# A change to a kernel

A Trainium2 kernel in raw Bass. Each change is traced through the code before it is run; then its result is given, and at the end why.

## The inputs

The reference program's inputs, by name, type and shape:

~~~text
x: float32 [16, 128, 256]
ctx_1024: float32 [16, 128, 128]
fside_BxSx2_0: float32 [16, 128, 2]
L0_attn_Wi: float32 [256, 256]
L0_attn_Wf: float32 [256, 256]
L0_attn_Wg: float32 [256, 256]
L0_attn_Wo: float32 [256, 256]
L0_attn_g_norm_weight: float32 [256]
L0_xattn_Wq: float32 [256, 256]
L0_xattn_Wkv: float32 [128, 512]
L0_xattn_Wout: float32 [256, 256]
L0_xattn_bout: float32 [256]
L0_ffn_w_gate: float32 [1024, 256]
L0_ffn_w_up: float32 [1024, 256]
L0_ffn_w_down: float32 [256, 1024]
~~~

## The kernel

This version passes the check below. Parts that the changes do not touch are left out, as marked.

~~~python
from contextlib import ExitStack
import concourse.bass as bass
from concourse import mybir
ALU = mybir.AluOpType
ACT = mybir.ActivationFunctionType
AX = mybir.AxisListType
F32 = mybir.dt.float32
F16 = mybir.dt.float16
P = 128
EPS = 1e-5
QMAX = 127.0
ROUND = 1536.0
def wait(eng, sem, value):
    if isinstance(value, int) and value <= 0:
        return
    eng.wait_ge(sem, value)
class Pipeline:
    def __init__(self, n, stages, unroll, first):
        self.n, self.stages, self.unroll, self.first = n, stages, unroll, first
    def at(self, step, s, only=None, **more):
        step(s % self.unroll, *[s - k if 0 <= s - k < self.n and (only is None or k in only) else None
                                for k in range(self.stages)], **more)
    def loop(self, eng, step):
        with eng.Fori(self.first, self.n // self.unroll) as turn:
            for u in range(self.unroll):
                step(u, *[turn * self.unroll + (u - k) for k in range(self.stages)])
def mixer_layer(nc, ctx, res, x, weights, gnw, B, S, D):
    G = 2
    NG = B // G
    DC = D // P
    GP = G * DC
    X, QS, region_w, region_g, ident, ident16, ones, K, psum, psum16, WqS, boutS, wmean = res
    ROOT = D ** -0.5
    I_, F_, G_, O_ = range(4)
    def sb(name, shape, dt=F32):
        return ctx.enter_context(nc.sbuf_tensor(name, shape, dt))
    def sem(name):
        return ctx.enter_context(nc.semaphore(name))
    n_w = 4 * DC * D
    W = region_w[:, 0:n_w].rearrange("p (n c d) -> p n c d", n=4, c=DC)
    Wlow = region_w[:, n_w:n_w + n_w // 2].bitcast(F16).rearrange("p (n c d) -> p n c d", n=4, c=DC)
    Wter = sb("Wter", [P, 4, DC, D], F16)
    WT = sb("WT", [P, DC, 4, D], F16)
# ... lines 44 to 48 left out
    junk = sb("junk", [P, 3, G, D], F16)
# ... lines 50 to 52 left out
    U = sb("U", [P, G, D], F16); XT = sb("XT", [P, G, DC, P], F16)
# ... lines 54 to 60 left out
    UO = sb("UO", [P, G, D], F16); OT = sb("OT", [P, G, DC, P], F16)
    Y = X; X1 = X
# ... lines 63 to 90 left out
    def span(t):
        return slice(t * G, (t + 1) * G) if isinstance(t, int) else bass.ds(t * G, G)
    def one(t, b):
        return slice(t * G + b, t * G + b + 1) if isinstance(t, int) else bass.ds(t * G + b, 1)
# ... lines 95 to 98 left out
    def loads(sp):
        for n, w in enumerate(weights):
            sp.dma_start(W[:, n], w.rearrange("(c p) d -> p c d", p=P)).then_inc(w_in[n], 16)
        sp.dma_start(gn[:], gnw.rearrange("(c p) -> p c", p=P), allow_slow_non_contiguous=True).then_inc(gn_in, 16)
        for n in range(4):
            sp.dma_start(X[:, 4 * n:4 * n + 4, :],
# ... lines 105 to 151 left out
    def scalar(act):
# ... lines 153 to 157 left out
        def step(_, f, m, b, c, d, e):
# ... lines 159 to 175 left out
            if e is not None:
                act.wait_ge(q_done, e + 1)
                act.activation(flat(QS[:, span(e), :]), flat(ps_y), ACT.Copy).then_inc(Q_done, 1)
            if m is not None:
                act.activation(flat(GG[:, span(m), :]), flat(ps_g), ACT.Copy)
# ... lines 181 to 194 left out
            if d is not None:
                act.wait_ge(x1T_done, d + 1)
                wait(act, q_done, d)
                act.activation(X1T[:], ps_x1t, ACT.Copy).then_inc(X1T_done, 1)
        return step
    def vector(dve):
# ... lines 201 to 221 left out
        def step(_, f, m, b, c, d, e):
            if f is not None:
                wait(dve, xT_done, f)
                for k in range(G):
                    ins = dve.tensor_scalar(U[:, k], tile(X, f, k), xq[:, one(f, k)], ROUND, ALU.mult, ALU.add)
# ... lines 227 to 251 left out
            if b is not None:
                dve.wait_ge(oo_done, b + 1)
                dve.tensor_reduce(oabs[:, span(b)], GG[:, span(b), :], AX.X, ALU.max,
# ... lines 255 to 282 left out
            if c is not None:
                dve.wait_ge(y_done, c + 1)
                for k in range(G):
                    ins = dve.scalar_tensor_tensor(out=tile(Y, c, k), in0=ps_y[:, k], scalar=do[:, one(c, k)],
                                                   in1=tile(X, c, k), op0=ALU.mult, op1=ALU.add,
# ... lines 288 to 383 left out
    def group(n):
        return slice(4 * n, 4 * n + 4)
    def x_squares(act, n):
        act.wait_ge(x_in[n], 16)
        for b in range(4 * n, 4 * n + 4):
            ins = act.activation(GG[:, b, :], X[:, b, :], ACT.Square, scale=ROOT, accum_out=xsq[:, b:b + 1])
# ... lines 390 to 396 left out
    def x_scales(dve, n):
        g, s = group(n), 5 * n
        dve.wait_ge(x_in[n], 16)
        dve.tensor_reduce(xabs[:, g], X[:, g, :], AX.X, ALU.max, apply_absolute_value=True).then_inc(xscale_done, 1)
# ... lines 401 to 414 left out
    return dict(x_squares=x_squares, x_rms=x_rms, x_scales=x_scales, loads=loads, gpsimd=gpsimd, scalar=scalar, vector=vector, tensor=tensor,
                steps=Pipeline(NG, 6, 1, 5), NG=NG, Q_done=Q_done, x1_done=x1_done, uo_done=uo_done,
# ... lines 417 to 426 left out
def attention_tables(nc, ctx, res, ctx_in, pos, Wq, Wkv, Wout, bout, B, S, D, HD):
    WqS, WkvS, WoutS, boutS, qcos, qsin, kcos, ksin, exp_scale, region_t = res
    PD = pos.shape[2]
    NF = HD // PD // 2
    A = B * PD * NF
    CD = ctx_in.shape[2]
    def sb(name, shape, dt=F32):
        return ctx.enter_context(nc.sbuf_tensor(name, shape, dt))
    def sem(name):
        return ctx.enter_context(nc.semaphore(name))
    ctx_all = region_t[:].rearrange("p (b d) -> p b d", b=B)
    pos_all = sb("pos_all", [P, B * PD])
    big = sb("big", [P, 3]); bigall = sb("bigall", [P, 3])
    sg = sb("sg", [P, 8])
# ... lines 441 to 447 stand in the diff
    def load_positions(sp):
        sp.dma_start(pos_all[:].rearrange("p (b a) -> p b a", a=PD), pos.rearrange("b s a -> s b a")).then_inc(pos_in, 16)
    def loads(sp):
        sp.dma_start(WqS[:], Wq.rearrange("(c p) d -> p c d", p=P)).then_inc(attn_in, 16)
# ... lines 452 to 458 stand in the diff
    def angles(dve):
        dve.wait_ge(pos_in, 16)
        view = arg[:, 0].rearrange("p (k f) -> p k f", f=NF)
        for f in range(NF):
            dve.tensor_scalar(view[:, :, f], pos_all[:], float(ROPE_BASE ** (-f / NF)), None,
                              ALU.mult).then_inc(step_done, 1)
        dve.wait_ge(step_done, NF)
# ... lines 466 to 469 left out
        dve.tensor_scalar(turns_i[:], turns[:], -ROUND32, None, ALU.add).then_inc(step_done, 1)
        dve.wait_ge(step_done, NF + 3)
        dve.scalar_tensor_tensor(out=arg1[:], in0=turns_i[:], scalar=-TWO_PI_HI, in1=arg[:], op0=ALU.mult,
                                 op1=ALU.add).then_inc(step_done, 1)
        dve.wait_ge(step_done, NF + 4)
        dve.scalar_tensor_tensor(out=arg2[:], in0=turns_i[:], scalar=TWO_PI_HI - TWO_PI, in1=arg1[:], op0=ALU.mult,
                                 op1=ALU.add).then_inc(step_done, 1)
# ... lines 477 to 483 stand in the diff
        dve.wait_ge(bigall_done, 1)
        dve.tensor_scalar(sg[:, 0:1], bigall[:, 0:1], D / QK_TOP, 1e-30, ALU.mult, ALU.max)
        dve.scalar_tensor_tensor(out=sg[:, 1:2], in0=bigall[:, 1:2], scalar=CD / QK_TOP, in1=bigall[:, 2:3],
                                 op0=ALU.mult, op1=ALU.mult).then_inc(step_done, 1)
        dve.wait_ge(step_done, NF + 6)
        dve.tensor_scalar(sg[:, 2:3], sg[:, 1:2], 1e-30, None, ALU.max).then_inc(step_done, 1)
        dve.wait_ge(step_done, NF + 7)
        dve.scalar_tensor_tensor(out=exp_scale[:], in0=sg[:, 0:1], scalar=float(HD) ** -0.5, in1=sg[:, 2:3],
# ... lines 492 to 498 left out
        for f, cos, sin in ((3, qcos, qsin), (4, kcos, ksin)):
            dve.tensor_scalar(cos[:], sc[:, 1], sg[:, f:f + 1], None, ALU.mult)
            pairs = sin[:].rearrange("p (a e) -> p a e", e=2)
            dve.tensor_scalar(pairs[:, :, 0], sc[:, 0], sg[:, f + 2:f + 3], None, ALU.mult)
            ins = dve.tensor_scalar(pairs[:, :, 1], sc[:, 0], sg[:, f:f + 1], None, ALU.mult)
        ins.then_inc(tables_done, 1)
    def scalar(act):
# ... lines 506 to 512 stand in the diff
    R = P // 4
    NT = H // 4
    NCH = 4
    HC = H // NCH
    NA = HD // 2
    NB = 4
    def sb(name, shape, dt=F32):
        return ctx.enter_context(nc.sbuf_tensor(name, shape, dt))
    def sem(name):
        return ctx.enter_context(nc.semaphore(name))
    CS = [sb(f"CS{i}", [P, P]) for i in range(2)]
    CT = sb("CT", [P, P])
    KS = sb("KS", [P, D])
    V = [region_g[:, i * H * R:(i + 1) * H * R].rearrange("p (h r) -> p h r", r=R) for i in range(NB)]
# ... lines 527 to 549 stand in the diff
    AT_done = sem("AT_done"); aT_done = sem("aT_done"); ATT_done = sem("ATT_done"); y_done = sem("y2_done")
    Y_done = sem("Y2_done"); mean_done = sem("mean2_done"); var_done = sem("var2_done"); t1_done = sem("t12_done")
    rstd_done = sem("rstd2_done")
    ps_L = psum[:, 0:2, :].rearrange("p b (h k) -> p b h k", k=P)
    ps_P = psum[:, 2:4, :].rearrange("p b (h k) -> p b h k", k=P)
    ps_T = psum16[:, 4, :].rearrange("p (t k) -> p t k", k=P)
    ps_m = psum16[0:H, 4, 0:P]
    ps_kv = psum[:, 5, :]
    ps_c = psum[:, 5, 0:P]
    ps_v = psum[:, 6, :].rearrange("p (n q) -> p n q", q=P)
    ps_po = psum[:, 7, :]
    ps_heads = psum[:, 7, :].rearrange("p (h r) -> p h r", r=R // 2)
    ps_at = psum[:, 7, 0:D].rearrange("p (c q) -> p c q", q=P)
# ... lines 563 to 568 stand in the diff
                i = ph % 2
                wait(sp, cT_done, t0 - 1)
                sp.dma_start(CS[i][:], ctx_in[t0]).then_inc(c_in[i], 16)
            if t3 is not None:
                i = (ph - 3) % NB
                sp.wait_ge(MT_done, t3 + 1)
                for j in range(4):
                    sp.dma_start(QT[i][R * j + 3 * HD:R * j + 3 * HD + 1, :, :],
                                 MT[NT * j:NT * j + NT, :]).then_inc(shift_in, 16)
        return step
    def gpsimd(pool):
# ... lines 580 to 582 left out
        nc.gpsimd.memset(KA[:], 0.0).then_inc(filled, 1)
        pool.wait_ge(filled, 1)
        nc.gpsimd.memset(KA[:, :, 3 * HD:3 * HD + 1], SHIFT_ROW).then_inc(filled, 1)
# ... lines 586 to 594 left out
        def step(ph, t0, t1_, t2, t3, t4, t5):
            if t0 is not None:
                wait(pool, q2_done, t0)
                rotate(QS[:, t0, :], qcos, qsin, t0, rqA, rqB, RQ, rq_prod, rq_done)
# ... lines 599 to 607 left out
            if t0 is not None:
                pool.wait_ge(k1_done, t0 + 1)
                wait(pool, kT_done, t0)
                nc.gpsimd.tensor_tensor(KA[:, :, HD:2 * HD], RK[:].rearrange("p (h d) -> p h d", d=HD),
                                        KA[:, :, 0:HD], ALU.subtract).then_inc(k2_done, 1)
# ... lines 613 to 617 left out
            if t0 is not None:
                pool.wait_ge(q1_done, t0 + 1)
                wait(pool, qT_done, t0)
                nc.gpsimd.tensor_tensor(QA[:, :, 2 * HD:3 * HD], RQ[:].rearrange("p (h d) -> p h d", d=HD),
                                        QA[:, :, 0:HD], ALU.subtract).then_inc(q2_done, 1)
        return step
    def scalar(act):
        def step(ph, t0, t1_, t2, t3, t4, t5, after_exp=None):
            def exp(t, c):
                if t is None:
                    return
                act.wait_ge(LT_done, NCH * t + c + 1)
                wait(act, pv_done, NCH * t + c - 1)
                act.activation(PB[c % 2][:], ps_P, ACT.Exp, scale=exp_scale[:, 0:1]).then_inc(exp_done, 1)
            if t0 is not None:
                act.wait_ge(cT_done, t0 + 1)
                wait(act, kv_done, t0)
                act.activation(CT[:], ps_c, ACT.Copy).then_inc(CT_done, 1)
            exp(t4, 2)
# ... lines 637 to 645 stand in the diff
                wait(act, rk_prod, t0)
                act.activation(KS[:], ps_kv[:, 0:D], ACT.Copy).then_inc(K_done, 1)
            if t4 is not None:
                act.wait_ge(pv_done, NCH * t4 + NCH)
                wait(act, poT_done, t4)
                act.activation(PO[:], ps_v, ACT.Copy).then_inc(PO_done, 1)
            if after_exp is not None:
# ... lines 653 to 662 stand in the diff
                wait(act, var_done, t5)
                act.activation(junk[:], Y[:, t5, :], ACT.Square, bias=nmean_r[:, col(t5)], scale=D ** -0.5,
                               accum_out=yvar[:, col(t5)]).then_inc(var_done, 1)
            if t4 is not None:
                act.wait_ge(aT_done, t4 + 1)
                wait(act, y_done, t4)
                act.activation(ATT[:], ps_at, ACT.Copy).then_inc(ATT_done, 1)
            exp(t3, 1)
        return step
    def vector(dve):
        dve.wait_ge(filled, 2)
        def step(ph, t0, t1_, t2, t3, t4, t5):
            def rowmax(c):
                if t2 is None:
                    return
# ... lines 678 to 693 stand in the diff
                wait(dve, AT_done, t4)
                dve.reciprocal(rs[:], ps_heads[:, :, HD]).then_inc(rs_done, 1)
            if t4 is not None:
                dve.wait_ge(rs_done, t4 + 1)
                wait(dve, aT_done, t4)
                dve.tensor_tensor(AT[:], ps_heads[:, :, 0:HD], rs[:].unsqueeze(2).broadcast_to([P, H, HD]),
                                  ALU.mult).then_inc(AT_done, 1)
            if t1_ is not None:
                dve.wait_ge(qT_done, t1_ + 1)
                dve.tensor_copy(QT[(ph - 1) % NB][:], ps_T).then_inc(QT_done, 1)
            rowmax(3)
            if t0 is not None:
                dve.wait_ge(rk_done, t0 + 1)
                wait(dve, kT_done, t0)
                ka = KA[:].rearrange("p h (r d) -> p h r d", d=HD)
                dve.tensor_copy(ka[:, :, 0:3:2], RK[:].rearrange("p (h d) -> p h d", d=HD).unsqueeze(2)
                                .broadcast_to([P, H, 2, HD])).then_inc(k1_done, 1)
            if t2 is not None:
                dve.wait_ge(max_done, NCH * t2 + NCH)
                wait(dve, mT_done, t2)
                dve.tensor_scalar(MN[:], M[:], -1.0 / SHIFT_ROW, None, ALU.mult).then_inc(mn_done, 1)
            if t5 is not None:
                dve.wait_ge(rstd_done, t5 + 1)
                dve.tensor_scalar(X2[:, t5, :], Y[:, t5, :], nmean[:, col(t5)], rstd[:, col(t5)], ALU.add,
                                  ALU.mult).then_inc(X2_done, 1)
# ... lines 719 to 722 left out
            if t0 is not None:
                dve.wait_ge(rq_done, t0 + 1)
                wait(dve, qT_done, t0)
                dve.tensor_copy(QA[:, :, 0:2 * HD].rearrange("p h (r d) -> p h r d", r=2),
                                RQ[:].rearrange("p (h d) -> p h d", d=HD).unsqueeze(2).broadcast_to([P, H, 2, HD])).then_inc(q1_done, 1)
            if t2 is not None:
                dve.wait_ge(mT_done, t2 + 1)
                wait(dve, shift_in, 64 * t2)
                dve.tensor_copy(MT[:], ps_m).then_inc(MT_done, 1)
        return step
    def tensor(pe):
        def step(ph, t0, t1_, t2, t3, t4, t5, after_exp=None):
            def logits(c):
                if t2 is None:
                    return
# ... lines 738 to 749 stand in the diff
                    return
                i = (ph - lag) % NB
# ... lines 752 to 761 stand in the diff
                    return
                if c == 0:
                    pe.wait_ge(V_done, t + 1)
                    wait(pe, PO_done, t)
                pe.wait_ge(exp_done, NCH * t + c + 1)
                for e in range(2):
                    for g in range(4):
                        h = HC * c + 2 * g + e
                        ins = pe.matmul(ps_v[R * g:R * g + R, c], V[(ph - lag) % NB][:, h],
                                        PB[c % 2][:, g // 2, 2 * (g % 2) + e],
                                        start=(e == 0), stop=(e == 1), tile_position=(0, R * g))
                ins.then_inc(pv_done, 1)
            logits(0)
            if t0 is not None:
                pe.wait_ge(c_in[ph % 2], 16 * (t0 // 2 + 1) if isinstance(t0, int) else (t0 + 2 - ph % 2) * 8)
                wait(pe, V_done, t0)
                pe.transpose(ps_c, CS[ph % 2][:], ident[:]).then_inc(cT_done, 1)
            logitsT(t4, 4, 2)
            values(t4, 4, 1)
            if t1_ is not None:
                pe.wait_ge(k2_done, t1_ + 1)
                wait(pe, MT_done, t1_ - 1)
                ka = KA[:].rearrange("p h r -> p (h r)")
                for n in range(NT):
                    ins = pe.transpose(ps_T[:, n], ka[:, n * P:(n + 1) * P], ident16[:])
                ins.then_inc(kT_done, 1)
# ... lines 788 to 790 left out
            if t0 is not None:
                pe.wait_ge(CT_done, t0 + 1)
                pe.matmul(ps_kv, CT[:], WkvS[:], start=True, stop=True).then_inc(kv_done, 1)
            logits(2)
            values(t4, 4, 3)
            if after_exp is not None:
                after_exp()
# ... lines 798 to 805 stand in the diff
                ins.then_inc(qT_done, 1)
            if t4 is not None:
                pe.wait_ge(PO_done, t4 + 1)
                wait(pe, Y_done, t4)
                for n in range(NCH):
                    ins = pe.transpose(ps_po[:, n * P:(n + 1) * P], PO[:, n], ident[:])
                ins.then_inc(poT_done, 1)
# ... lines 813 to 821 left out
            if t4 is not None:
                pe.wait_ge(ATT_done, t4 + 1)
                for n in range(DC):
                    ins = pe.matmul(ps_y, ATT[:, n], WoutS[:, n], start=(n == 0), stop=(n == DC - 1))
                ins.then_inc(y_done, 1)
            if t2 is not None:
                pe.wait_ge(mn_done, t2 + 1)
                if t1_ is not None:
                    pe.wait_ge(QT_done, t1_ + 1)
                pe.transpose(ps_m, MN[:].rearrange("p j t -> p (j t)"), ident16[:]).then_inc(mT_done, 1)
        return step
    def fill_values(pool, i):
# ... lines 834 to 845 stand in the diff
    DC, IC = D // P, I // P
    n_w = 3
    size = IC * D
    NT = 2 * n_w
    def sb(name, shape, dt=F32):
        return ctx.enter_context(nc.sbuf_tensor(name, shape, dt))
    def sem(name):
        return ctx.enter_context(nc.semaphore(name))
    raw = region_k[:, 0:n_w * size].rearrange("p (n k) -> p n k", n=n_w)
    low = region_k[:, n_w * size:n_w * size + size // 2].bitcast(F16)
    ter = region_w[:, 0:n_w * size // 2].bitcast(F16).rearrange("p (n k) -> p n k", n=n_w)
    wabs = sb("fwabs", [P, n_w]); thr = sb("fthr", [P, n_w]); nthr = sb("fnthr", [P, n_w])
    w_in = [sem(f"fw_in{n}") for n in range(n_w)]
    abs_done = sem("abs_done"); tot_done = sem("tot_done"); mean_done = sem("fmean_done"); thr_done = sem("fthr_done")
    low_done = sem("low_done"); ter_done = sem("ter_done"); T_done = sem("T_done"); WT_done = sem("fWT_done")
    WT2_done = sem("fWT2_done")
    ps_t = [psum16[:, 2 + b % 2, :] for b in range(NT)]
    ps_tot = psum[:, 7, 0:n_w]
    def loads(sp):
        for n, w in enumerate((w_gate, w_up, w_down)):
            sp.dma_start(raw[:, n].rearrange("p (c d) -> p c d", c=w.shape[0] // P),
# ... lines 867 to 871 left out
    def total(pe):
        pe.wait_ge(abs_done, n_w)
        pe.matmul(ps_tot, ones[:], wabs[:], start=True, stop=True).then_inc(tot_done, 1)
        pe.wait_ge(mean_done, 1)
    def thresholds(dve):
        dve.wait_ge(tot_done, 1)
        dve.tensor_scalar(wmean[:, 4:4 + n_w], ps_tot, 1.0 / (D * I), EPS, ALU.mult, ALU.add).then_inc(mean_done, 1)
        dve.wait_ge(mean_done, 1)
        dve.tensor_scalar(thr[:], wmean[:, 4:4 + n_w], 0.5, None, ALU.mult)
        dve.tensor_scalar(nthr[:], wmean[:, 4:4 + n_w], -0.5, None, ALU.mult).then_inc(thr_done, 1)
        dve.wait_ge(thr_done, 1)
    def ternary(dve, n):
        wait(dve, ter_done, n)
        dve.tensor_scalar(low, raw[:, n], nthr[:, n:n + 1], None, ALU.is_lt).then_inc(low_done, 1)
        dve.wait_ge(low_done, n + 1)
        dve.scalar_tensor_tensor(out=ter[:, n], in0=raw[:, n], scalar=thr[:, n:n + 1], in1=low,
                                 op0=ALU.is_gt, op1=ALU.subtract).then_inc(ter_done, 1)
    def transposes(pe, n):
        pe.wait_ge(ter_done, n_w)
# ... lines 891 to 904 left out
    def second_bank(act, n):
        act.wait_ge(T_done, 2 * n + 2)
        act.activation(FW[:, 2 * n + 1], ps_t[1], ACT.Copy).then_inc(WT2_done, 1)
    return dict(loads=loads, magnitudes=magnitudes, total=total, thresholds=thresholds, ternary=ternary,
                transposes=transposes, first_bank=first_bank, second_bank=second_bank, n_w=n_w,
                ter_done=ter_done, WT_done=WT_done, WT2_done=WT2_done)
def ffn_layer(nc, ctx, res, out, B, S, D, I):
    X2, region_q, region_g, FW, ident16, K, wmean, psum, psum16 = res
    DC, IC = D // P, I // P
# ... lines 914 to 917 left out
    def sb(name, shape, dt=F32):
        return ctx.enter_context(nc.sbuf_tensor(name, shape, dt))
    def sem(name):
        return ctx.enter_context(nc.semaphore(name))
# ... lines 922 to 924 left out
    U = sb("FU", [P, D], F16); XT = sb("FXT", [P, DC, P], F16)
    SG = region_q[:, 0:I]
    HH = region_q[:, I:3 * I].rearrange("p (b i) -> p b i", b=2)
    UH = region_q[:, 3 * I:3 * I + I // 2].bitcast(F16)
    HT = region_g[:, I:2 * I].bitcast(F16).rearrange("p (b c q) -> p b c q", b=2, q=P)
# ... lines 930 to 934 left out
    junk = region_g[:, 0:D // 2].bitcast(F16)
# ... lines 936 to 948 left out
    def col(t):
        return slice(t, t + 1) if isinstance(t, int) else bass.ds(t, 1)
    def half(n):
        return slice(n * HI, n * HI + HI)
    def sync(sp):
        with sp.Fori(0, B) as t:
            sp.wait_ge(out_done, t + 1)
            sp.dma_start(out[t], OUT[:, t, :]).then_inc(stored, 16)
        sp.wait_ge(stored, 16 * B)
    def gpsimd(pool):
        def step(ph, t0_, t1_, t2, t3, t4, t5, t6):
            if t2 is not None:
                n = 4 * t2
                pool.wait_ge(habs_done, t2 + 1)
                nc.gpsimd.tensor_tensor(t0[:, 0:1], habs[:, col(t2)], us[:, col(t2)], ALU.mult).then_inc(chain, 1)
# ... lines 964 to 969 left out
                nc.gpsimd.tensor_tensor(hs[:, col(t2)], t0[:, 2:3], wmean[:, DOWN:DOWN + 1], ALU.mult)
                pool.wait_ge(chain, n + 4)
                nc.gpsimd.tensor_tensor(hq[:, col(t2)], t0[:, 3:4], us[:, col(t2)], ALU.mult).then_inc(hscale_done, 1)
# ... lines 973 to 983 left out
    def scalar(act):
        def step(ph, t0_, t1_, t2, t3, t4, t5, t6):
            if t1_ is not None:
                for n in range(2):
                    act.wait_ge(gate_done[n], t1_ + 1)
                    wait(act, hh_done[n], t1_)
                    act.activation(SG[:, half(n)], ps_gate[n], ACT.Silu,
# ... lines 991 to 996 left out
            if t3 is not None:
                act.wait_ge(hT_done, t3 + 1)
                wait(act, y_done, t3 - 1)
                act.activation(HT[:, (ph + 1) % 2], ps_hT, ACT.Copy, bias=-ROUND).then_inc(HT_done, 1)
            if t2 is not None:
                act.wait_ge(hscale_done, t2 + 1)
                wait(act, hT_done, t2)
                act.activation(UH[:], HH[:, ph], ACT.Copy, bias=ROUND, scale=hq[:, col(t2)]).then_inc(uh_done, 1)
        return step
    def vector(dve):
        def step(ph, t0_, t1_, t2, t3, t4, t5, t6):
# ... lines 1008 to 1014 left out
            if t1_ is not None:
                hh = HH[:, (ph + 1) % 2]
                for n in range(2):
# ... lines 1018 to 1020 left out
                    dve.tensor_tensor(hh[:, half(n)], SG[:, half(n)], ps_up[n], ALU.mult).then_inc(hh_done[n], 1)
# ... lines 1022 to 1026 left out
            if t1_ is not None:
                for n in range(2):
                    dve.wait_ge(hh_done[n], t1_ + 1)
                dve.tensor_reduce(habs[:, col(t1_)], hh, AX.X, ALU.max,
# ... lines 1031 to 1036 left out
    def tensor(pe):
        def step(ph, t0_, t1_, t2, t3, t4, t5, t6):
            if t1_ is not None:
                pe.wait_ge(XT_done, t1_ + 1)
                for n in range(2):
                    for psx, w, free, done in ((ps_gate, gateT, sg_done, gate_done), (ps_up, upT, hh_done, up_done)):
                        wait(pe, free[n], t1_)
                        for c in range(DC):
                            ins = pe.matmul(psx[n], XT[:, c], w[c][:, half(n)], start=(c == 0), stop=(c == DC - 1))
# ... lines 1046 to 1058 left out
            if t4 is not None:
                pe.wait_ge(HT_done, t4 + 1)
                wait(pe, Y_done, t4)
                for c in range(IC):
                    ins = pe.matmul(ps_y, HT[:, ph, c], downT[:, c], start=(c == 0), stop=(c == IC - 1))
                ins.then_inc(y_done, 1)
        return step
    def scales(dve, group, lo, hi):
        t = slice(lo, hi)
        dve.tensor_reduce(xabs[:, t], X2[:, t, :], AX.X, ALU.max, apply_absolute_value=True).then_inc(scales_done, 1)
# ... lines 1069 to 1076 left out
    return dict(sync=sync, gpsimd=gpsimd, scalar=scalar, vector=vector, tensor=tensor, scales=scales,
                steps=Pipeline(B, 7, 2, 3))
# ... lines 1079 to 1086 left out
def decoder_layer(nc, x, ctx_in, pos, Wi, Wf, Wg, Wo, gnw, Wq, Wkv, Wout, bout, w_gate, w_up, w_down, out):
    B, S, D = x.shape
    H = 32
    HD = D // H
    I = w_gate.shape[0]
    assert S == P and ctx_in.shape[2] == P
    with ExitStack() as ctx:
        def sb(name, shape, dt=F32):
            return ctx.enter_context(nc.sbuf_tensor(name, shape, dt))
        DC = D // P
        X = sb("X", [P, B, D])
        region_q = sb("region_q", [P, B * D])
        region_k = sb("region_k", [P, 3 * 2 * I + I])
# ... lines 1100 to 1102 left out
        QS = region_q[:].rearrange("p (b d) -> p b d", b=B)
        ident = sb("ident", [P, P]); ident16 = sb("ident16", [P, P], F16); ones = sb("ones", [P, P])
        K = Constants(sb, B)
        wmean = sb("wmean", [P, 8])
        WqS = sb("WqS", [P, DC, D]); WkvS = sb("WkvS", [P, 2 * D]); WoutS = sb("WoutS", [P, DC, D])
        boutS = sb("boutS", [P, D])
        qcos = sb("qcos", [P, B * HD // 2]); qsin = sb("qsin", [P, B * HD]); kcos = sb("kcos", [P, B * HD // 2])
        ksin = sb("ksin", [P, B * HD]); exp_scale = sb("exp_scale", [P, 1])
        FW = sb("FW", [P, 6, I], F16)
        psum = ctx.enter_context(nc.psum_tensor("psum", [P, 8, 512], F32))
        psum16 = psum[:].bitcast(F16)
        tables = attention_tables(nc, ctx, (WqS, WkvS, WoutS, boutS, qcos, qsin, kcos, ksin, exp_scale, region_t),
                                  ctx_in, pos, Wq, Wkv, Wout, bout, B, S, D, HD)
        mixer = mixer_layer(nc, ctx, (X, QS, region_w, region_g, ident, ident16, ones, K, psum, psum16, WqS, boutS,
                                      wmean), x, (Wi, Wf, Wg, Wo), gnw, B, S, D)
        attn = attention_layer(nc, ctx, (X, QS, region_k, region_g, region_t, ident, ident16, K, psum, psum16, WkvS,
                                         WoutS, qcos, qsin, kcos, ksin, exp_scale), ctx_in, B, S, D, H, HD)
        ffw = ffn_weights(nc, ctx, (FW, region_k, region_w, ident16, ones, wmean, psum, psum16), w_gate, w_up, w_down,
                          D, I)
        ffn = ffn_layer(nc, ctx, (X, region_q, region_g, FW, ident16, K, wmean, psum, psum16), out, B, S, D, I)
# ... lines 1123 to 1127 left out
        F_LOOP = ffn["steps"].first * ffn["steps"].unroll
        F_ALL = B + ffn["steps"].stages - 1
        LAST_EXP = A_ALL - BESIDE + 1
        NG, NCH = mixer["NG"], attn["NCH"]
        with nc.Block() as block:
            @block.sync
            def _(sp):
                tables["load_positions"](sp)
# ... lines 1136 to 1141 stand in the diff
                attn["steps"].loop(sp, step)
                for s in range(A_END, A_ALL):
                    attn["steps"].at(step, s)
                ffn["sync"](sp)
            @block.gpsimd
# ... lines 1147 to 1153 stand in the diff
                    if s == 0:
                        mixer["x_rms"](pool, 1)
                    if s == 1:
                        mixer["x_rms"](pool, 2)
                    if s == 2:
                        mixer["x_rms"](pool, 3)
# ... lines 1160 to 1166 stand in the diff
                    attn["fill_values"](pool, k)
                mixer["steps"].at(mix, M_END)
                for k in range(BESIDE):
                    mixer["steps"].at(mix, M_END + 1 + k)
                    if k < 2:
                        pool.wait_ge(mixer["uo_done"], 2 * (k + 2) + 2 if k == 0 else NG)
                        attn["fill_values"](pool, k + 2)
                    if k == 0:
# ... lines 1175 to 1182 stand in the diff
                attn["steps"].loop(pool, att)
                feed = ffn["gpsimd"](pool)
                for s in range(A_END, A_ALL):
                    attn["steps"].at(att, s)
                    if s >= A_ALL - BESIDE:
                        ffn["steps"].at(feed, s - (A_ALL - BESIDE))
                for s in range(BESIDE, F_LOOP):
                    ffn["steps"].at(feed, s)
# ... lines 1191 to 1194 left out
            def _(act):
                act.preload_act_table_set("silu_and_others")
                mix = mixer["scalar"](act)
                tables["scalar"](act)
                mixer["x_squares"](act, 0)
                for s in range(mixer["steps"].first):
# ... lines 1201 to 1207 left out
                    if s < 2:
                        ffw["magnitudes"](act, s)
                    if s == 1:
                        ffw["magnitudes"](act, 2)
                mixer["steps"].loop(act, mix)
                mixer["steps"].at(mix, M_END)
                act.preload_act_table_set("exp_and_others")
                att = attn["scalar"](act)
# ... lines 1216 to 1227 stand in the diff
                feed = ffn["scalar"](act)
                def silu_table():
                    act.preload_act_table_set("silu_and_others")
                for s in range(A_END, A_ALL):
                    attn["steps"].at(att, s, after_exp=silu_table if s == LAST_EXP else None)
                    if s == LAST_EXP:
                        act.wait_ge(attn["rq_done"], B)
                    if s >= A_ALL - BESIDE:
# ... lines 1236 to 1242 left out
            def _(dve):
                tables["angles"](dve)
                mix = mixer["vector"](dve)
                for s in range(mixer["steps"].first):
# ... lines 1247 to 1253 left out
                    if s == 1:
                        tables["factors"](dve)
                    if s == 2:
                        ffw["thresholds"](dve)
                    if s == 3:
                        ffw["ternary"](dve, 0)
                    if s == 4:
                        ffw["ternary"](dve, 1)
                        ffw["ternary"](dve, 2)
                mixer["steps"].loop(dve, mix)
                mixer["steps"].at(mix, M_END)
                att = attn["vector"](dve)
# ... lines 1266 to 1275 stand in the diff
                feed = ffn["vector"](dve)
                for s in range(A_END, A_ALL):
                    attn["steps"].at(att, s)
                    if s >= A_ALL - BESIDE:
                        dve.wait_ge(attn["rq_done"], B)
                        ffn["steps"].at(feed, s - (A_ALL - BESIDE))
                    if s == A_END + 1:
                        dve.wait_ge(attn["X2_done"], 1 * B // 4)
                        ffn["scales"](dve, 0, 0 * B // 4, 1 * B // 4)
                    if s == A_END + 2:
                        dve.wait_ge(attn["X2_done"], 3 * B // 4)
                        ffn["scales"](dve, 1, 1 * B // 4, 3 * B // 4)
                dve.wait_ge(attn["X2_done"], 4 * B // 4)
# ... lines 1289 to 1291 left out
                ffn["steps"].loop(dve, feed)
                for s in range(B, F_ALL):
                    ffn["steps"].at(feed, s)
            @block.tensor
            def _(pe):
                mix = mixer["tensor"](pe)
                for s in range(mixer["steps"].first):
                    mixer["steps"].at(mix, s)
# ... lines 1300 to 1306 stand in the diff
                banks = mixer["banks_read"]
                pe.wait_ge(banks["i"], NG)
                pe.wait_ge(banks["g"], NG)
                for k in range(BESIDE):
                    mixer["steps"].at(mix, M_END + 1 + k)
                    ffw["transposes"](pe, k)
                    if k == 0:
                        pe.wait_ge(banks["ni"], NG)
# ... lines 1315 to 1317 left out
                        pe.wait_ge(banks["xT"], NG)
                        pe.wait_ge(banks["oT"], NG)
                    attn["steps"].at(att, k)
                mixer["steps"].at(mix, M_END + 1 + BESIDE)
                pe.wait_ge(ffw["WT_done"], ffw["n_w"])
                pe.wait_ge(ffw["WT2_done"], ffw["n_w"])
                pe.wait_ge(banks["h"], NG)
# ... lines 1325 to 1330 stand in the diff
                feed = ffn["tensor"](pe)
                GATE_UP = 1
                def gate_up():
                    pe.wait_ge(attn["max_done"], NCH * B)
                    pe.wait_ge(attn["exp_done"], NCH * B)
                    ffn["steps"].at(feed, GATE_UP, only=(GATE_UP,))
                for s in range(A_END, A_ALL):
                    attn["steps"].at(att, s, after_exp=gate_up if s == LAST_EXP else None)
                    if s == A_ALL - BESIDE:
                        pe.wait_ge(attn["MT_done"], B)
                    if s == A_ALL - BESIDE + 2:
                        pe.wait_ge(attn["V_done"], B)
# ... lines 1343 to 1369 left out
~~~

## The check

Each version is built for the chip and then run in the instruction-level simulator with its race detector on. The run must end, and the outputs must be finite and agree with the reference within bounds. A version can fail by a data race, a semaphore race, a deadlock, NaN or inf, wrong values, a read of memory that it has not written, or a refusal by the build. The simulator fills memory that was never written with NaN and refuses most reads of bytes that still belong to an earlier tile.

## Change 1, to the kernel above

~~~diff
--- before.py
+++ after.py
@@ -441,7 +441,7 @@
     arg = sb("arg", [P, 2, A]); turns = sb("turns", [P, 2, A]); turns_i = sb("turns_i", [P, 2, A])
     arg1 = sb("arg1", [P, 2, A]); arg2 = sb("arg2", [P, 2, A]); arg3 = sb("arg3", [P, 2, A])
     sc = sb("sc", [P, 2, A])
-    attn_in = sem("attn_in"); pos_in = sem("pos_in")
+    attn_in = sem("attn_in"); out_in = sem("out_in"); pos_in = sem("pos_in")
     big_done = sem("big_done"); bigall_done = sem("bigall_done"); step_done = sem("step_done")
     arg_done = sem("arg_done"); sin_done = sem("sin_done")
     tables_done = sem("tables_done")
@@ -452,7 +452,11 @@
         sp.dma_start(boutS[:], bout.rearrange("(a d) -> a d", a=1).broadcast_to([P, D])).then_inc(attn_in, 16)
         sp.dma_start(WkvS[:], Wkv).then_inc(attn_in, 16)
         sp.dma_start(ctx_all[:], ctx_in.rearrange("b s d -> s b d")).then_inc(attn_in, 16)
-        sp.dma_start(WoutS[:], Wout.rearrange("(c p) d -> p c d", p=P)).then_inc(attn_in, 16)
+    def load_out(sp):
+        for k in range(4):
+            for i in range(4):
+                at, head = HD * (4 * k + i), HD * (4 * i + k)
+                sp.dma_start(WoutS[at:at + HD], Wout.rearrange("(c p) d -> p c d", p=P)[head:head + HD]).then_inc(out_in, 16)
     def gpsimd(pool):
         pool.wait_ge(big_done, 3)
         nc.gpsimd.partition_all_reduce(bigall[:], big[:], P, bass.bass_isa.ReduceOp.max).then_inc(bigall_done, 1)
@@ -477,7 +481,7 @@
         dve.wait_ge(step_done, NF + 5)
         dve.tensor_scalar(arg3[:], arg2[:], PI_BELOW, -PI_BELOW, ALU.min, ALU.max).then_inc(arg_done, 1)
     def factors(dve):
-        dve.wait_ge(attn_in, 5 * 16)
+        dve.wait_ge(attn_in, 4 * 16)
         dve.tensor_reduce(big[:, 0:1], WqS[:], AX.XY, ALU.max, apply_absolute_value=True).then_inc(big_done, 1)
         dve.tensor_reduce(big[:, 1:2], WkvS[:, 0:D], AX.X, ALU.max, apply_absolute_value=True).then_inc(big_done, 1)
         dve.tensor_reduce(big[:, 2:3], ctx_all[:], AX.XY, ALU.max, apply_absolute_value=True).then_inc(big_done, 1)
@@ -506,7 +510,7 @@
         act.wait_ge(arg_done, 1)
         act.activation(sc[:], arg3[:], ACT.Sin).then_inc(sin_done, 1)
     return dict(load_positions=load_positions, loads=loads, gpsimd=gpsimd, angles=angles, factors=factors,
-                scalar=scalar, tables_done=tables_done, attn_in=attn_in)
+                scalar=scalar, tables_done=tables_done, attn_in=attn_in, load_out=load_out, out_in=out_in)
 def attention_layer(nc, ctx, res, ctx_in, B, S, D, H, HD):
     X1, QS, region_k, region_g, region_t, ident, ident16, K, psum, psum16, WkvS, WoutS, qcos, qsin, kcos, ksin, exp_scale = res
     DC = D // P
@@ -527,23 +531,22 @@
     rqA = sb("rqA", [P, D]); rqB = sb("rqB", [P, D]); rkA = sb("rkA", [P, D]); rkB = sb("rkB", [P, D])
     RQ = sb("RQ", [P, D]); RK = sb("RK", [P, D])
     QA = sb("QA", [P, H, R], F16); KA = sb("KA", [P, H, R], F16)
-    nq, nk = NT * P // 2, NT * 4 * P // 2
+    nq = NT * P // 2
     QT = [region_t[:, i * nq:(i + 1) * nq].bitcast(F16).rearrange("p (n q) -> p n q", q=P) for i in range(NB)]
-    kt_space = [sb(f"kt{i}", [P, nk])[:] for i in range(NB - 1)] + [region_k[:, 0:nk]]
-    KT = [space.bitcast(F16).rearrange("p (n j q) -> p n j q", j=4, q=P) for space in kt_space]
+    KT = [sb(f"kt{i}", [P, NT, P], F16) for i in range(NB)]
     M = sb("M", [P, 4, NT]); MN = sb("MN", [P, 4, NT], F16); MT = sb("MT", [H, P], F16)
     PB = [sb(f"PB{i}", [P, 2, HC // 2, P]) for i in range(2)]
     PO = sb("PO", [P, NCH, P]); rs = sb("rs", [P, H]); AT = sb("AT", [P, H, HD]); ATT = sb("ATT", [P, DC, P])
     Y = X1; X2 = X1
     ysum = sb("y2sum", [P, B]); nmean = sb("n2mean", [P, B]); yvar = sb("y2var", [P, B])
     rstd = sb("r2std", [P, B]); nmean_r = sb("n2mean_r", [P, B]); t1 = sb("t12", [P, 1]); junk = sb("junk2", [P, D], F16)
-    filled = sem("filled"); V_filled = sem("V_filled"); KT_filled = sem("KT_filled"); X2_done = sem("X2_done")
+    filled = sem("filled"); V_filled = sem("V_filled"); X2_done = sem("X2_done")
     c_in = [sem(f"c_in{i}") for i in range(2)]
     cT_done = sem("cT_done"); CT_done = sem("CT_done"); kv_done = sem("kv_done"); K_done = sem("K_done"); V_done = sem("V_done")
     rq_prod = sem("rq_prod"); rq_done = sem("rq_done"); rk_prod = sem("rk_prod"); rk_done = sem("rk_done")
     q1_done = sem("q1_done"); k1_done = sem("k1_done"); q2_done = sem("q2_done"); k2_done = sem("k2_done")
     kT_done = sem("kT_done"); qT_done = sem("qT_done"); QT_done = sem("QT_done")
-    KT_low_done = sem("KT_low_done"); KT_high_done = sem("KT_high_done")
+    KT_done = sem("KT_done")
     L_done = sem("L_done"); max_done = sem("max_done"); mn_done = sem("mn_done"); mT_done = sem("mT_done")
     MT_done = sem("MT_done"); shift_in = sem("shift_in"); LT_done = sem("LT_done"); exp_done = sem("exp_done")
     pv_done = sem("pv_done"); PO_done = sem("PO_done"); poT_done = sem("poT_done"); rs_done = sem("rs_done")
@@ -563,6 +566,8 @@
     ps_y = psum[:, 7, 0:D]
     def col(t):
         return slice(t, t + 1) if isinstance(t, int) else bass.ds(t, 1)
+    def slots(c):
+        return 4 * (c // 2), 2 * (c % 2)
     def sync(sp):
         def step(ph, t0, t1_, t2, t3, t4, t5):
             if t0 is not None:
@@ -637,9 +642,7 @@
             if t1_ is not None:
                 act.wait_ge(kT_done, t1_ + 1)
                 wait(act, LT_done, NCH * (t1_ - 3))
-                for j in range(2, 4):
-                    ins = act.activation(KT[(ph - 1) % NB][R * j:R * j + R, :, j], ps_T[R * j:R * j + R], ACT.Copy)
-                ins.then_inc(KT_high_done, 1)
+                act.activation(KT[(ph - 1) % NB][:], ps_T, ACT.Copy).then_inc(KT_done, 1)
             exp(t4, 3)
             if t0 is not None:
                 act.wait_ge(kv_done, t0 + 1)
@@ -653,10 +656,14 @@
                 after_exp()
             if t0 is not None:
                 vt = V[ph][:].rearrange("p (g e) r -> p g (e r)", e=2)
-                vs = ps_kv[:, D:2 * D].rearrange("p (g e d) -> p g e d", e=2, d=HD)
+                vs = ps_kv[:, D:2 * D].rearrange("p (h d) -> p h d", d=HD)
+                vs = vs.rearrange("p (a g e k) d -> p a k g e d", a=2, e=2, k=4)
+                pairs = vt.rearrange("p (a k g) r -> p a k g r", a=2, k=4)
                 wait(act, pv_done, NCH * (t0 - 3))
-                act.activation(vt[:, :, 0:HD], vs[:, :, 0], ACT.Copy)
-                act.activation(vt[:, :, R + R // 2:R + R // 2 + HD], vs[:, :, 1], ACT.Copy).then_inc(V_done, 1)
+                for half in range(2):
+                    act.activation(pairs[:, half, :, :, 0:HD], vs[:, half, :, :, 0], ACT.Copy)
+                    ins = act.activation(pairs[:, half, :, :, R + R // 2:R + R // 2 + HD], vs[:, half, :, :, 1], ACT.Copy)
+                ins.then_inc(V_done, 1)
             exp(t3, 0)
             if t5 is not None:
                 act.wait_ge(mean_done, t5 + 1)
@@ -678,16 +685,10 @@
                 dve.wait_ge(L_done, NCH * t2 + c + 1)
                 if c == 0:
                     wait(dve, mn_done, t2)
-                dve.tensor_reduce(M[:, :, 2 * c:2 * c + 2].rearrange("p j n -> p n j"), ps_L, AX.X,
-                                  ALU.max).then_inc(max_done, 1)
+                n, j = slots(c)
+                dve.tensor_reduce(M[:, j:j + 2, n:n + 4], ps_L, AX.X, ALU.max).then_inc(max_done, 1)
             rowmax(0)
             rowmax(1)
-            if t1_ is not None:
-                dve.wait_ge(kT_done, t1_ + 1)
-                wait(dve, LT_done, NCH * (t1_ - 3))
-                for j in range(2):
-                    ins = dve.tensor_copy(KT[(ph - 1) % NB][R * j:R * j + R, :, j], ps_T[R * j:R * j + R])
-                ins.then_inc(KT_low_done, 1)
             rowmax(2)
             if t4 is not None:
                 dve.wait_ge(poT_done, t4 + 1)
@@ -738,12 +739,14 @@
                 i = (ph - 2) % NB
                 if c == 0:
                     pe.wait_ge(QT_done, t2 + 1)
-                    pe.wait_ge(KT_low_done, t2 + 1)
-                    pe.wait_ge(KT_high_done, t2 + 1)
+                    pe.wait_ge(KT_done, t2 + 1)
                 wait(pe, max_done, NCH * t2 + c)
-                for b in range(2):
-                    n = 2 * c + b
-                    ins = pe.matmul(ps_L[:, b], QT[i][:, n], KT[i][:, n], start=True, stop=True)
+                n, j = slots(c)
+                for k in range(4):
+                    for b in range(2):
+                        rows = slice(R * (j + b), R * (j + b) + R)
+                        ins = pe.matmul(ps_L[:, b, k], QT[i][rows, n + k], KT[i][rows, n + k], start=True, stop=True,
+                                        tile_position=(R * (j + b), 0))
                 ins.then_inc(L_done, 1)
             def logitsT(t, lag, c):
                 if t is None:
@@ -752,10 +755,12 @@
                 if c == 0:
                     pe.wait_ge(shift_in, 64 * t + 64)
                 wait(pe, exp_done, NCH * t + c)
-                for b in range(2):
-                    for j in range(4):
-                        n = 2 * c + b
-                        ins = pe.matmul(ps_P[:, b, j], KT[i][:, n, j], QT[i][:, n], start=True, stop=True)
+                n, j = slots(c)
+                for k in range(4):
+                    for b in range(2):
+                        rows = slice(R * (j + b), R * (j + b) + R)
+                        ins = pe.matmul(ps_P[:, b, k], KT[i][rows, n + k], QT[i][rows, n + k], start=True, stop=True,
+                                        tile_position=(R * (j + b), 0))
                 ins.then_inc(LT_done, 1)
             def values(t, lag, c):
                 if t is None:
@@ -798,8 +803,7 @@
             logitsT(t3, 3, 0)
             if t1_ is not None:
                 pe.wait_ge(q2_done, t1_ + 1)
-                pe.wait_ge(KT_low_done, t1_ + 1)
-                pe.wait_ge(KT_high_done, t1_ + 1)
+                pe.wait_ge(KT_done, t1_ + 1)
                 qa = QA[:].rearrange("p h r -> p (h r)")
                 for n in range(NT):
                     ins = pe.transpose(ps_T[:, n], qa[:, n * P:(n + 1) * P], ident16[:])
@@ -834,12 +838,8 @@
         nc.gpsimd.memset(V[i], 0.0).then_inc(V_filled, 1)
         pool.wait_ge(V_filled, 2 * i + 1)
         nc.gpsimd.memset(V[i].rearrange("p (g e) r -> p g (e r)", e=2)[:, :, HD:2 * R:R + R // 2], 1.0).then_inc(V_filled, 1)
-    def fill_keys(buffers):
-        for i in buffers:
-            nc.gpsimd.memset(kt_space[i], 0.0).then_inc(KT_filled, 1)
     return dict(sync=sync, gpsimd=gpsimd, scalar=scalar, vector=vector, tensor=tensor, fill_values=fill_values,
-                fill_keys=fill_keys, steps=Pipeline(B, 6, NB, 2), NCH=NCH, V_filled=V_filled,
-                KT_filled=KT_filled, X2_done=X2_done, rq_done=rq_done, MT_done=MT_done, max_done=max_done,
+                steps=Pipeline(B, 6, NB, 2), NCH=NCH, V_filled=V_filled, X2_done=X2_done, rq_done=rq_done, MT_done=MT_done, max_done=max_done,
                 exp_done=exp_done, V_done=V_done, PO_done=PO_done)
 def ffn_weights(nc, ctx, res, w_gate, w_up, w_down, D, I):
     FW, region_k, region_w, ident16, ones, wmean, psum, psum16 = res
@@ -1136,6 +1136,7 @@
                 mixer["loads"](sp)
                 tables["loads"](sp)
                 ffw["loads"](sp)
+                tables["load_out"](sp)
                 step = attn["sync"](sp)
                 for s in range(A_LOOP):
                     attn["steps"].at(step, s)
@@ -1147,7 +1148,6 @@
             def _(pool):
                 mix = mixer["gpsimd"](pool)
                 att = attn["gpsimd"](pool)
-                attn["fill_keys"]((0, 1, 2))
                 mixer["x_rms"](pool, 0)
                 for s in range(mixer["steps"].first):
                     mixer["steps"].at(mix, s)
@@ -1160,7 +1160,7 @@
                     if s == 1:
                         tables["gpsimd"](pool)
                     if s == 2:
-                        pool.wait_ge(tables["attn_in"], 5 * 16)
+                        pool.wait_ge(tables["attn_in"], 4 * 16)
                 mixer["steps"].loop(pool, mix)
                 for k in range(2):
                     pool.wait_ge(mixer["uo_done"], 2 * k + 2)
@@ -1175,8 +1175,6 @@
                         pool.wait_ge(tables["tables_done"], 1)
                     pool.wait_ge(mixer["Q_done"], k // 2 + 1)
                     attn["steps"].at(att, k)
-                pool.wait_ge(ffw["ter_done"], ffw["n_w"])
-                attn["fill_keys"]((3,))
                 pool.wait_ge(mixer["Q_done"], NG)
                 for s in range(BESIDE, A_LOOP):
                     attn["steps"].at(att, s)
@@ -1216,12 +1214,10 @@
                 for k in range(BESIDE):
                     mixer["steps"].at(mix, M_END + 1 + k)
                     act.wait_ge(attn["V_filled"], 2 * k + 2)
-                    act.wait_ge(attn["KT_filled"], 2)
                     attn["steps"].at(att, k)
                     ffw["second_bank"](act, k)
                 mixer["steps"].at(mix, M_END + 1 + BESIDE)
                 act.wait_ge(attn["V_filled"], 2 * BESIDE + 2)
-                act.wait_ge(attn["KT_filled"], 4)
                 for s in range(BESIDE, A_LOOP):
                     attn["steps"].at(att, s)
                 attn["steps"].loop(act, att)
@@ -1266,10 +1262,8 @@
                 for k in range(BESIDE):
                     mixer["steps"].at(mix, M_END + 1 + k)
                     ffw["first_bank"](dve, k)
-                    dve.wait_ge(attn["KT_filled"], 2)
                     attn["steps"].at(att, k)
                 dve.wait_ge(mixer["x1_done"], NG)
-                dve.wait_ge(attn["KT_filled"], 4)
                 for s in range(BESIDE, A_LOOP):
                     attn["steps"].at(att, s)
                 attn["steps"].loop(dve, att)
@@ -1300,7 +1294,7 @@
                     if s == 2:
                         ffw["total"](pe)
                     if s == 3:
-                        pe.wait_ge(tables["attn_in"], 5 * 16)
+                        pe.wait_ge(tables["attn_in"], 4 * 16)
                 mixer["steps"].loop(pe, mix)
                 mixer["steps"].at(mix, M_END)
                 att = attn["tensor"](pe)
@@ -1325,6 +1319,7 @@
                 pe.wait_ge(banks["x1T"], NG)
                 pe.wait_ge(banks["y"], NG)
                 pe.wait_ge(banks["q"], NG)
+                pe.wait_ge(tables["out_in"], 16 * 16)
                 for s in range(BESIDE, A_LOOP):
                     attn["steps"].at(att, s)
                 attn["steps"].loop(pe, att)
~~~

### Trace

1. Hunks in order.
- `attention_tables`: new semaphore `out_in`; `WoutS` leaves `loads` and goes to `load_out`, 16 DMAs with permuted rows; `factors` waits 64 instead of 80.
- `attention_layer`: `KT` becomes four [P, NT, P] F16 tensors; `kt_space`, `KT_filled`, `KT_low_done`, `KT_high_done` go, `KT_done` comes.
- New `slots(c)`.
- Scalar: one copy of `ps_T` (bank 4) into `KT`; the V copies permute heads.
- Vector: `rowmax` writes another part of `M`; the low KT copy and its two waits go.
- Tensor: `logits` (banks 0, 1) and `logitsT` (banks 2, 3) use 32-row tiles; the waits become `KT_done`.
- `fill_keys` and its calls and waits go, with Pool's `ter_done` wait; the `attn_in` waits become 64; the tensor queue waits `out_in` for 256.

2. Sizes. `ps_kv` is a 512-column bank with k and v halves, so D = 256, H = 32, HD = 8, R = 32, NT = 8, DC = 2, NCH = 4, HC = 8. The 16 pieces of 8 rows make 128 partitions.

3. Counts. `loads` keeps `WqS`, `boutS`, `WkvS`, `ctx_all`: four DMAs, 64, which matches every `attn_in` wait, each the full total. `out_in` gets 16 × 16 = 256 and its one wait is 256, so no partial count is relied on. `WoutS` is read at `pe.matmul(ps_y, ATT[:, n], WoutS[:, n]` under t4, so from step 4; the wait stands before `range(BESIDE, A_LOOP)`. `V_filled` reaches 8 and is awaited as `2 * BESIDE + 2`, so BESIDE = 3 and the wait precedes step 4. No printed line blocks `load_out` on the tensor queue, so no cycle shows. Closed.

4. Head placement. `KA` viewed "(h r)" in blocks of 128 puts head 4n+j on partitions 32j..32j+31 of block n, for K and Q alike. `slots`: c=0 gives (0,0), c=1 (0,2), c=2 (4,0), c=3 (4,2). `ps_L[:, b, k]` is head 4(n+k)+j+b. `M[:, j:j+2, n:n+4]` receives [P,2,4] indexed (b,k), hence M[j+b, n+k]; the four chunks tile all of 4 × 8. The shift DMA takes `MT[NT * j:NT * j + NT]` to row 32j+24, which agrees with M's order.

5. Does the V order agree with `PB`? `values` is unchanged: slot 8c+2g+e reads `PB[:, g // 2, 2*(g % 2)+e]`, that is slot 8c+4b+k. With c = 2a+f, slot 16a+8f+4b+k must hold head 16a+4k+2f+b. The V write: `pairs` addresses slot 16a+4k'+2g'+e', and `vs` split "(a g e k)" gives head 16a+8g'+4e'+k'. Put k' = 2f+b and k = 2g'+e': slot 16a+8f+4b+k, head 16a+4k+2f+b. Equal. Example: slot 5 (k'=1, g'=0, e'=1) gets head 5; chunk 0 with b=1, k=1 is head 4·1+0+1 = 5. Slot 2 gets head 8; b=0, k=2 is head 8.

6. Does `WoutS` follow? AT is in slot order: chunk n, partition 8(4k'+i) with i = 2g'+e', head 16n+4i+k'. `load_out` sends rows `HD * (4 * i + k)` of each chunk to `HD * (4 * k + i)`. They match for both c values. V's shapes are [P,4,2,8] on both sides, three free dims; even slots go to 0:8, odd to 16:24, as the ones columns expect.

7. Row tiles and PSUM. The Trainium skill's PSUM page says two TensorE writes from different row tiles into one bank collide. Chunk 0: row tile 0 always writes bank 0 (b=0), row tile 1 always bank 1. Chunk 1 uses row tiles 2 and 3 on the same banks: are they separated? `wait(pe, max_done, NCH * t2 + c)` demands 4·t2+1 first, so chunk 0 has been written and read. `logitsT` has `wait(pe, exp_done, NCH * t + c)` likewise, on banks 2 and 3. Every product is a single start/stop matmul in its own 128 columns, so a cleared bit loses no partial sum. Operands both start at partition 32(j+b), equal to the tile row, and the output starts at 0: legal. The order across row tiles for the last `.then_inc` is covered by the TensorE page: matmuls complete in program order.

8. The removed DVE block held `wait(dve, LT_done, NCH * (t1_ - 3))`, which also guarded the overwrite of `QT[(ph - 1) % NB]`. Is that write now loose? It waits `qT_done` ≥ t1+1. That transpose follows `pe.wait_ge(KT_done, t1_ + 1)`, and Activation signals that after its own `LT_done` wait. For t1 = 4: LT_done ≥ 4 (tile 0's four chunks), then KT_done 5, then qT_done 5, then the QT copy. The shift DMA into that slot was awaited before those `logitsT`. In a middle trip, t1 = 9, the value is 24, tile 5's last chunk; slot 5 % 4 = 9 % 4. For t1 = 15 it is 48, tile 11. Closed by the chain.

9. The removed `kT_done` wait on DVE: the `KA` rewrite keeps its own `wait(dve, kT_done, t0)`. ps_T: the Q transposes wait `KT_done`, so Activation has read bank 4. The next K transposes wait `MT_done` t1−1; for t1=1 that wait is void, but `logits(0)` at t2=0 has already waited `QT_done` 1. No bank overlap appears.

10. KT's bytes. One Activation copy covers all 128 partitions and all 8 blocks; the zero fill is no longer needed, since a row tile contracts only its own 32 rows. Rows 25 to 31 come from `KA`'s memset; QA's fill lies in left-out lines, and its copy into QT is unchanged. Space: before, three tensors of 8 KiB; now four of 2 KiB, so it shrinks.

11. Removed fills: Pool's `ter_done` wait guarded only its write to `region_k`, which attention no longer touches. V fills keep `V_filled`, which Activation still awaits before each V write. The Pool wait on `Q_done` NG remains.

12. Deadlock: Activation's KT copy stands where the high copy stood, between `exp(t4, 2)` and `exp(t4, 3)`, and the tensor queue already waited on that copy in the same step. A DVE dependency disappears; none is added. V's WAR wait, `pv_done` ≥ 4(t0−3), still precedes all four V writes, and V_done rides on the last of a strict FIFO queue.

13. Weighing: the riskiest accesses are the QT overwrite without its own LT wait, closed by `pe.wait_ge(KT_done, t1_ + 1)`, and the head permutation, closed by the `load_out` indices. No fault is found in the printed lines; the forecast is a pass.

Verdict before the run: it passes the check (chance of passing: 90 in 100).

### Result

The version passed the check. It also gave the right result on a Trainium2 chip.

## Why change 1 passed

A near version failed with a semaphore race:

~~~text
SemaphoreRace: The program ends on core 0 but no engine of the core is ordered after these semaphore increments. Wait for each on core 0 before the program ends (a plain Pool drain also waits for Pool's own DMAs):
  semaphore $101 out_in: SP (I-69) (incremented it to 16), SP (I-70) (incremented it to 32), SP (I-71) (incremented it to 48), 12 more, and last SP (I-84) (incremented it to 256)
~~~

From that version to this one:

~~~diff
--- before.py
+++ after.py
@@ -1320,4 +1320,5 @@
                 pe.wait_ge(banks["y"], NG)
                 pe.wait_ge(banks["q"], NG)
+                pe.wait_ge(tables["out_in"], 16 * 16)
                 for s in range(BESIDE, A_LOOP):
                     attn["steps"].at(att, s)
~~~

The new DMA stream is where the version could most easily break. `load_out` issues 16 DMAs on `out_in`; the single `WoutS` load that they replace counted on `attn_in`. The line that keeps it right is `pe.wait_ge(tables["out_in"], 16 * 16)`, placed before `range(BESIDE, A_LOOP)`.

The near version differs only by that line. Its message lists increments from SP (I-69), reaching 16, to SP (I-84), reaching 256: exactly the 16 pieces, with no engine ordered after them. The rule comes from the message: each of these DMA increments must be waited for before the program ends. The wait also orders the DMAs before the first `pe.matmul(ps_y, ATT[:, n], WoutS[:, n]`. The near version's message does not name a fault at that read of `WoutS`.

The Trainium skill's DMA page says only the full total means that all data has landed; 256 is that total for 16 DMAs.

The remaining risks close in the code. The V write and the row order in `load_out` use the same head permutation. Paired row tiles write different banks, and chunks sharing banks are separated by the `max_done` and `exp_done` waits. The `QT` overwrite is ordered through `KT_done`.

The trace in hindsight. The forecast was right. Step 3 decided the case the near version broke: 16 × 16 = 256 matches the one wait, which stands ahead of the first `WoutS` read. It treated that wait as an arrival guard and did not mention that the program's end also needs it; step 13 ranked the `QT` overwrite and the head order above it.

Steps 5 and 6 recount correctly: slot 5 holds head 5, slot 2 holds head 8, and `load_out` agrees. Step 8's values 4, 24 and 48 also hold.

Step 6 relied on the AT transposes, and step 10 on QA's fill, both in left-out lines; step 3's claim about cycles covers printed lines only. The simulator pass supports these in that run, and the separate chip run gave the right result.

To carry over. When a load moves to its own semaphore, count its increments and find a wait for the full total that precedes the first read and leaves no increment unordered at the program's end. When heads are reordered, follow the same permutation through every producer and weight row.
